# Retiming of the route scatters, weight splits and loads, and the per-step routing work beside the expert loop

A Trainium2 kernel in raw Bass, reviewed for correctness before it was run.

## The reference

~~~python
import numpy as np
import jax
import jax.numpy as jnp
def _softmax(x, axis=-1):
    return jax.nn.softmax(x, axis=axis)
def _gelu(x):
    return jax.nn.gelu(x, approximate=True)
def _silu(x):
    return jax.nn.silu(x)
def _sigmoid(x):
    return jax.nn.sigmoid(x)
def _layernorm(x, axis=-1, eps=1e-05):
    m = jnp.mean(x, axis=axis, keepdims=True)
    v = jnp.var(x, axis=axis, keepdims=True)
    return (x - m) / jnp.sqrt(v + eps)
def _scatter_add(tgt, idx, src, axis=0):
    return tgt.at[idx].add(src)
def _segment_sum(src, seg, n):
    return jax.ops.segment_sum(src, seg, n)
kernel_name = 'mk_cond_resid_d2_seqx_r4_6ac99e'
def setup_inputs(seed: int=0):
    np.random.seed(seed)
    _w = jnp.asarray
    def _rec_inputs():
        import jax
        import jax.numpy as jnp
        _rk = jax.random.key(seed)
        x = -0.000125 + 0.9999 * jax.random.normal(jax.random.fold_in(_rk, 1), (16, 256, 256), jnp.float32)
        _lenS = 256 - jax.random.randint(jax.random.fold_in(_rk, 7), (16,), 0, max(1, 256 // 4) + 1, jnp.int32)
        _lenS2 = 256 - jax.random.randint(jax.random.fold_in(_rk, 8), (16,), 0, max(1, 256 // 4) + 1, jnp.int32)
        cond_1024 = jax.random.uniform(jax.random.fold_in(_rk, 11), (16, 256), jnp.float32, 0.0, 0.999927)
        return (x, cond_1024)
    x, cond_1024 = _rec_inputs()
    def _L0_cond_setup():
        import jax, jax.numpy as jnp
        import numpy as np
        DT = 0.001
        key = jax.random.key(seed)
        k1, k2 = jax.random.split(key)
        inputs = jax.random.normal(k1, (16, 512, 256), dtype=jnp.float32)
        initial_state = jax.random.uniform(k2, (16, 256), dtype=jnp.float32)
        return {'inputs': inputs, 'initial_state': initial_state}
    _L0_cond_all = _L0_cond_setup()
    _L0_cond_in = {k: v for k, v in _L0_cond_all.items() if k in ()}
    del _L0_cond_all
    def _L1_cond_setup():
        import jax, jax.numpy as jnp
        import numpy as np
        D, HS, HE, E, K = (256, 512, 256, 8, 2)
        B, T = (4, 256)
        N_SHARED = 1
        key = jax.random.key(seed)
        ks = jax.random.split(key, 9)
        g = lambda k, shape, s: jax.random.normal(k, shape, jnp.float32) * s
        return {'x': g(ks[0], (B, T, D), 1.0), 't_emb': g(ks[1], (B, D), 1.0), 'router_W': g(ks[2], (2 * D, E), 0.01), 'router_bias': jnp.zeros((E,), jnp.float32), 'w1': g(ks[3], (D, HS), 0.02), 'w3': g(ks[4], (D, HS), 0.02), 'w2': g(ks[5], (HS, D), 0.02), 'W1e': g(ks[6], (E, D, HE), 0.02), 'W2e': g(ks[7], (E, HE, D), 0.02)}
    _L1_cond_all = _L1_cond_setup()
    _L1_cond_in = {k: v for k, v in _L1_cond_all.items() if k in ('router_W', 'router_bias', 'w1', 'w3', 'w2', 'W1e', 'W2e')}
    del _L1_cond_all
    return {'x': x, 'cond_1024': cond_1024, 'L1_cond_router_W': _L1_cond_in['router_W'], 'L1_cond_router_bias': _L1_cond_in['router_bias'], 'L1_cond_w1': _L1_cond_in['w1'], 'L1_cond_w3': _L1_cond_in['w3'], 'L1_cond_w2': _L1_cond_in['w2'], 'L1_cond_W1e': _L1_cond_in['W1e'], 'L1_cond_W2e': _L1_cond_in['W2e']}
def reference(x, cond_1024, L1_cond_router_W, L1_cond_router_bias, L1_cond_w1, L1_cond_w3, L1_cond_w2, L1_cond_W1e, L1_cond_W2e):
    import jax
    import jax.numpy as jnp
    def _L0_cond_ref(inputs, initial_state):
        import jax, jax.numpy as jnp
        import numpy as np
        DT = 0.001
        rates = jax.nn.relu(inputs) * DT
        c = initial_state[:, None, :] + jnp.cumsum(rates, axis=1)
        fl = jnp.floor(c)
        prev = jnp.concatenate([jnp.floor(initial_state)[:, None, :], fl[:, :-1, :]], axis=1)
        spikes = fl - prev
        return spikes / DT
    def _L1_cond_ref(x, t_emb, router_W, router_bias, w1, w3, w2, W1e, W2e):
        import jax, jax.numpy as jnp
        import numpy as np
        D, HS, HE, E, K = (256, 512, 256, 8, 2)
        B, T = (4, 256)
        N_SHARED = 1
        Bb, Tt, C = x.shape
        xf = x.reshape(-1, C)
        tf = jnp.broadcast_to(t_emb[:, None, :], (Bb, Tt, C)).reshape(-1, C)
        N = xf.shape[0]
        shared = jax.nn.silu(xf @ w1) * (xf @ w3) @ w2
        s = jax.nn.sigmoid((jnp.concatenate([xf, tf], axis=-1) @ router_W).astype(jnp.float32))
        sel_scores = s + router_bias
        _, topk_idx = jax.lax.top_k(sel_scores, K)
        s_sel = jnp.take_along_axis(s, topk_idx, axis=1)
        denom = s_sel.sum(axis=1, keepdims=True)
        gates = jnp.where(denom > 1e-09, s_sel / (denom + 1e-09), 1.0 / K).astype(x.dtype)
        combine = jnp.zeros((N, E), x.dtype).at[jnp.arange(N)[:, None], topk_idx].add(gates)
        h = jax.nn.gelu(jnp.einsum('nc,ech->enh', xf, W1e), approximate=False)
        y = jnp.einsum('enh,ehc->enc', h, W2e)
        routed = jnp.einsum('ne,enc->nc', combine, y)
        return ((shared + routed) / (N_SHARED + K)).reshape(Bb, Tt, C)
    x = x + _L0_cond_ref(x, cond_1024)
    x = x + _L1_cond_ref(x, cond_1024, L1_cond_router_W, L1_cond_router_bias, L1_cond_w1, L1_cond_w3, L1_cond_w2, L1_cond_W1e, L1_cond_W2e)
    return x
_drawn_inputs = setup_inputs
def setup_inputs(seed=0):
    import zlib
    import numpy as np
    out = dict(_drawn_inputs(seed))
    spreads = {'L1_cond_router_bias': (0.0, 0.646)}
    factors = {'L1_cond_router_W': 5.024, 'L1_cond_W1e': 4.891, 'L1_cond_W2e': 4.037}
    for name, (base, spread) in spreads.items():
        noise = np.random.default_rng([zlib.crc32(name.encode()), seed]).standard_normal(out[name].shape)
        drawn = base * np.exp(spread * noise) if base else spread * noise
        out[name] = jnp.asarray(drawn.astype(out[name].dtype))
    for name, factor in factors.items():
        out[name] = (out[name] * factor).astype(out[name].dtype)
    return out
~~~

## The kernel before

This version passed the check below.

Parts that the change does not touch are left out, as marked.

~~~python
import concourse.bass as bass
from concourse import mybir
from contextlib import ExitStack
P = 128
T = 256
GT = 512
CHUNK = 1024
STAGE_END = (8, 24, 40, 72)
def build_spiking_moe(nc, x_t, cond_t, router_w, router_b, w_all, out, x_slots, y_rows):
    F32 = mybir.dt.float32
    F32R = mybir.dt.float32r
    I32 = mybir.dt.int32
    ALU = mybir.AluOpType
    ACT = mybir.ActivationFunctionType
    AX = mybir.AxisListType
    CC, _, N = x_t.shape
    C = CC * P
    NB = cond_t.shape[2]
    E = router_b.shape[0]
    NG = N // GT
    NS = NG // 2
    BG = GT // T
    TT = GT // P
    NT = N // P
    ROUTES = NG // 2
    RT = NT // ROUTES
    RB = NB // ROUTES
    SB = 4
    UP_S, EXP = 0, 2 * CHUNK
    SHARED_CHUNKS = EXP // CHUNK
    NCHUNK = SHARED_CHUNKS + E
    SPACE = N + P
    DUMMY = E * SPACE
    STEPS = STAGE_END[-1] // 2
    STAGES = len(STAGE_END)
    PADS = 15
    XR = 4
    UNITS = NT // 2
    YR = 5
    DT = 0.001
    PER_SPIKE = 999.99993896484375
    THIRD = 1.0 / 3.0
    W = BG * (T + 1)
    LONGEST = max(b - a for a, b in zip((0,) + STAGE_END, STAGE_END))
    PS_RANK = 2 * RT * E
    PS_TOTAL = PS_RANK + RT * E
    PS_COND = GT - NB * E
    assert STAGE_END[-1] * P >= 2 * N + E * (P - 1) and NG == 8 and ROUTES == STAGES
    for n, end in enumerate(STAGE_END[:-1]):
        assert end * P <= 2 * (n + 1) * RT * P - E * (P - 1) + P - 1
    ctx = ExitStack()
    with ctx:
        def sb(name, shape, dt=F32):
            return ctx.enter_context(nc.sbuf_tensor(name, shape, dt))
        def sem(name):
            return ctx.enter_context(nc.semaphore(name))
        w_hi = sb("w_hi", [P, NCHUNK * CHUNK], F32R)
        w_lo = sb("w_lo", [P, NCHUNK * CHUNK], F32R)
        w_down = sb("w_down", [P, CHUNK])
        base = sb("base", [P, NT, C])
        w_raw_s = base[:, NT - 4 * SHARED_CHUNKS:NT, :].rearrange("p (k t) c -> p k (t c)", k=SHARED_CHUNKS)
        xg = sb("xg", [P, XR, 2, C])
        w_raw_e = xg[:, :, :, :].rearrange("p (k r) u c -> p k (r u c)", k=2)
# ... lines 64 to 150 left out
        ps = [ctx.enter_context(nc.psum_tensor(f"ps{n}", [P, GT], F32)) for n in range(4)]
        ps_d = [ctx.enter_context(nc.psum_tensor(f"ps_d{n}", [P, GT], F32)) for n in range(2)]
        ps_x, ps_h = [ps[0], ps_d[0]], [ps[2], ps_d[1]]
        ps_r = ctx.enter_context(nc.psum_tensor("ps_r", [P, GT], F32))
        ps_t = ctx.enter_context(nc.psum_tensor("ps_t", [P, GT], F32))
        s_w = [sem(f"w_loaded{n}") for n in range(NCHUNK)]
        s_wneg = sem("minus_w_hi_made")
        s_wlo = [sem(f"w_lo_made{n}") for n in range(NCHUNK)]
        s_small = sem("small_loaded")
        s_cond = sem("cond_loaded")
# ... lines 161 to 187 left out
        s_yidx = sem("y_index_step")
        s_scat = [sem(f"x1_rows_scattered{n}") for n in range(ROUTES)]
        s_dummy = sem("dummy_rows_cleared")
        s_pad = sem("pad_rows_cleared")
# ... lines 192 to 213 left out
        CONSTS, GATE_STEPS, Y_STEPS = 19, 11, 8
# ... lines 215 to 219 left out
        def home_of(g):
            return TT * (NS + g) if g < NS else TT * (g - NS)
        def stage_of(s):
            return sum(2 * s >= end for end in STAGE_END)
        def hid_of(g, b):
            return first_hid[:, b, :] if g == NS and b < 2 else hid[:, b, :]
        block = ctx.enter_context(nc.Block())
        @block.sync
        def _(sp):
            def load_x(g, c):
# ... lines 230 to 235 left out
                sp.dma_start(x1k[n][:, c, :], x_t[c, :, bass.ds(g * GT, GT)]).then_inc(s_x[n][c], 16)
            def load_w(k):
                sp.dma_start(w_raw_s[:, k, :], w_all[:, k * CHUNK:(k + 1) * CHUNK]).then_inc(s_w[k], 16)
            row_of = {}
# ... lines 240 to 253 left out
            def load_tiles(s):
# ... lines 255 to 261 left out
                if s < XR:
                    sp.wait_ge(s_wneg, NCHUNK)
                if s % 2 == 0:
                    load_rows(s)
# ... lines 266 to 280 left out
            load_x(0, 1)
            for k in range(SHARED_CHUNKS):
                load_w(k)
            sp.dma_start(w_down[:, :], w_all[:, NCHUNK * CHUNK:(NCHUNK + 1) * CHUNK]).then_inc(s_wdown, 16)
            sp.dma_start(rw[:, :, :], router_w).then_inc(s_small, 16)
            sp.dma_start(rb[:, :], router_b.partition_broadcast(P)).then_inc(s_small, 16)
            for g in range(1, 4):
                for c in range(CC):
                    load_x(g, c)
            sp.wait_ge(s_const, CONSTS)
            sp.dma_start(x_slots[bass.ds(DUMMY, E * P), :].rearrange("(p t) c -> p t c", p=P),
                         zeros[:, :].unsqueeze(1).to_broadcast([P, E, C])).then_inc(s_dummy, 16)
            for g in range(4, NG):
                for c in range(CC):
                    load_x(g, c)
            for s in range(3):
                load_tiles(s)
            for s in range(STEPS + 3):
                if s >= 3:
                    store_y(s - 3)
                if s + 3 < STEPS:
                    load_tiles(s + 3)
                if s in (PADS, PADS + 1):
                    clear_pads(4 * (s - PADS))
            for u in range(UNITS):
                store_out(u)
            sp.wait_ge(s_out, 16 * UNITS)
        @block.gpsimd
        def _(pool):
            def load_w(k):
                if k >= SHARED_CHUNKS + 2:
                    pool.wait_ge(s_wneg, k - 1)
                nc.gpsimd.dma_start(w_raw_e[:, k % 2, :], w_all[:, k * CHUNK:(k + 1) * CHUNK]).then_inc(s_w[k], 16)
            def add_w(k):
                cols = slice(k * CHUNK, (k + 1) * CHUNK)
                pool.wait_ge(s_wneg, k + 1)
                nc.gpsimd.dma_start(w_lo[:, cols], w_all[:, cols], accum_op=ALU.add).then_inc(s_wlo[k], 16)
            def shared_step(g, n):
                if n in (0, 1, 2, 4):
                    pool.wait_ge(s_up, g * SB + (1, 2, 3, None, 4)[n])
                else:
                    pool.wait_ge(s_down, g * SB + (None, None, None, 1, None, 2, 3, 4)[n])
            def expert_step(s, late):
                if late:
                    pool.wait_ge(s_edn, s - 2)
                else:
                    pool.wait_ge(s_eup, s)
            def scatter(r, first=0, end=RT):
                pool.wait_ge(s_slot, r + 1)
                for t in range(first, end):
                    g = (r * RT + t) // TT
                    if r < 2:
                        shared_step(2 + r, t)
                    else:
                        expert_step(2 + t // 2 if r == 2 else 8 + t, t % 2 == 1)
                    pool.wait_ge(s_xev, 2 * g + 1 + t % TT // 2)
                    for k in range(2):
                        nc.gpsimd.indirect_dma_start(
                            x_slots, bass.IndirectOffsetOnAxis(ap=slot_i[:, k, r * RT + t:r * RT + t + 1], axis=0),
                            base[:, rows_at(g) + t % TT, :], None).then_inc(s_scat[r], 16)
            def gather_y(u):
                par = u % YR
                after(pool, s_comb, u - YR + 1)
                if u == 2:
                    pool.wait_ge(s_down, NS * SB + 2)
                for t in range(2):
                    if 2 * u + t >= 4:
                        shared_step(NS + (2 * u + t - 4) // 8, (2 * u + t - 4) % 8)
                    for k in range(2):
                        nc.gpsimd.indirect_dma_start(
                            yv[par][:, 2 * t + k, :], None, y_rows,
                            bass.IndirectOffsetOnAxis(ap=y_i[:, k, 2 * u + t:2 * u + t + 1], axis=0)
                        ).then_inc(s_yv[par], 16)
            nc.gpsimd.memset(mask[:, :], 1.0).then_inc(s_const, 1)
            nc.gpsimd.memset(by_batch(rates[0])[:, :, 0:1], 0.0).then_inc(s_const, 1)
            nc.gpsimd.memset(by_batch(rates[1])[:, :, 0:1], 0.0).then_inc(s_const, 1)
            pool.wait_ge(s_const, 1)
            nc.gpsimd.memset(by_batch(mask[:, :])[:, :, 0:1], 0.0).then_inc(s_const, 1)
            nc.gpsimd.memset(ident[:, :], 0.0).then_inc(s_const, 1)
            nc.gpsimd.memset(earlier[:, :], 1.0).then_inc(s_const, 1)
            nc.gpsimd.memset(same_e[:, :, :], 1.0).then_inc(s_const, 1)
            nc.gpsimd.memset(zeros[:, :], 0.0).then_inc(s_const, 1)
            nc.gpsimd.memset(member[0][:, :, 0:1], 0.0).then_inc(s_const, 1)
            nc.gpsimd.memset(done_t[:, :], 0.0).then_inc(s_const, 1)
            nc.gpsimd.memset(left[:, :], 0.0).then_inc(s_const, 1)
            nc.gpsimd.memset(shift[:, 0:1], 0.0).then_inc(s_const, 1)
            nc.gpsimd.iota(count[:, :], pattern=[[1, P]], base=0, channel_multiplier=0,
                           allow_small_or_imprecise_dtypes=True).then_inc(s_const, 1)
            nc.gpsimd.iota(count_p[:, :], pattern=[[P, P]], base=0, channel_multiplier=0,
                           allow_small_or_imprecise_dtypes=True).then_inc(s_const, 1)
            nc.gpsimd.iota(first_e[:, :], pattern=[[SPACE, E + 1]], base=0, channel_multiplier=0,
                           allow_small_or_imprecise_dtypes=True).then_inc(s_const, 1)
            nc.gpsimd.iota(back_e[:, :], pattern=[[-1, E]], base=E, channel_multiplier=0,
                           allow_small_or_imprecise_dtypes=True).then_inc(s_const, 1)
            pool.wait_ge(s_const, 16)
            nc.gpsimd.affine_select(out=ident[:, :], in_=ident[:, :], compare_op=ALU.not_equal, fill=1.0,
                                    base=0, pattern=[[-1, P]], channel_multiplier=1).then_inc(s_const, 1)
            nc.gpsimd.affine_select(out=earlier[:, :], in_=earlier[:, :], compare_op=ALU.is_gt, fill=0.0,
                                    base=0, pattern=[[1, P]], channel_multiplier=-1).then_inc(s_const, 1)
            nc.gpsimd.memset(same_e[:, :, 0:1], 0.0).then_inc(s_const, 1)
            for k in range(SHARED_CHUNKS):
                add_w(k)
            load_w(SHARED_CHUNKS)
            load_w(SHARED_CHUNKS + 1)
            for k in range(SHARED_CHUNKS, SHARED_CHUNKS + 4):
                add_w(k)
                load_w(k + 2)
            scatter(0, 0, 4)
            for k in range(SHARED_CHUNKS + 4, NCHUNK):
                add_w(k)
                if k + 2 < NCHUNK:
                    load_w(k + 2)
                scatter(0, 4 + k - SHARED_CHUNKS - 4, 5 + k - SHARED_CHUNKS - 4)
            for r in range(1, ROUTES):
                scatter(r)
            for k in range(NCHUNK):
                pool.wait_ge(s_wlo[k], 16)
            for n in range(2):
                pool.wait_ge(s_yst[n], 16 * STEPS // 2)
            pool.wait_ge(s_ext, STEPS)
            pool.wait_ge(s_gate, GATE_STEPS)
            pool.wait_ge(s_yidx, Y_STEPS)
            for u in range(UNITS):
                gather_y(u)
        @block.scalar
        def _(act_e):
            def make_rates(g, c):
                act_e.wait_ge(s_x[g % 4][c], 16 * (g // 4 + 1))
                after(act_e, s_scan[c], g)
                nc.scalar.activation(by_batch(rates[c])[:, :, 1:T + 1],
                                     x1k[g % 4][:, c, :].rearrange("p (b t) -> p b t", b=BG),
                                     ACT.Relu, scale=DT).then_inc(s_rate[c], 1)
            def round_up(g, c):
                act_e.wait_ge(s_cond, 16)
                act_e.wait_ge(s_scan[c], g + 1)
                after(act_e, s_spike, g)
                for b in range(BG):
                    nc.scalar.activation(by_batch(floors[c])[:, b, :], by_batch(sums[c])[:, b, :], ACT.Identity,
                                         bias=cond[:, c, BG * g + b:BG * g + b + 1]).then_inc(s_int[c], 1)
            def split_w(k):
                act_e.wait_ge(s_w[k], 16)
                raw = w_raw_s[:, k, :] if k < SHARED_CHUNKS else w_raw_e[:, k % 2, :]
                cols = slice(k * CHUNK, (k + 1) * CHUNK)
                nc.scalar.activation(w_hi[:, cols], raw, ACT.Copy)
                nc.scalar.activation(w_lo[:, cols], raw, ACT.Copy, scale=-1.0).then_inc(s_wneg, 1)
            def split(g):
                act_e.wait_ge(s_x1, g + 1)
                after(act_e, s_up, g * SB)
                after(act_e, s_xlo, g)
                nc.scalar.activation(x_hi[:, :, :], x1k[g % 4][:, :, :], ACT.Copy).then_inc(s_xhi, 1)
            def split_first():
                act_e.wait_ge(s_x1, 1)
                for c in range(CC):
                    nc.scalar.activation(x_hi[:, c, :], x1k[0][:, c, :], ACT.Copy).then_inc(
                        s_xhi if c == CC - 1 else s_part, 1)
            def copy_rows(g, r):
                act_e.wait_ge(s_xt, 2 * g + r + 1)
                if g >= NS:
                    act_e.wait_ge(s_scat[(g - NS) // 2], 16 * 2 * RT)
                    act_e.wait_ge(s_base, 2 * (g - NS + 1))
                nc.scalar.activation(base[:, bass.ds(rows_at(g) + 2 * r, 2), :].rearrange("p t c -> p (t c)"),
                                     ps_t[:, :], ACT.Copy).then_inc(s_xev, 1)
            def scores(r):
                act_e.wait_ge(s_lsum, r + 1)
                nc.scalar.activation(score[:, r * RT:(r + 1) * RT, :], logit[:, :, :], ACT.Sigmoid).then_inc(s_score, 1)
# ... lines 446 to 453 left out
            def beside(g, at):
                if g == 0:
                    if at == 0:
                        copy_rows(0, 1)
                        cond_kept()
                    elif at == 1:
                        make_rates(2, 0)
                        make_rates(2, 1)
                    elif at == 2:
                        split_w(2)
                    elif at == 3:
                        round_up(2, 0)
                    elif at == 4:
                        round_up(2, 1)
                    elif at == 5:
                        make_rates(3, 0)
                        make_rates(3, 1)
                    elif at == 7:
                        split(1)
                        copy_rows(1, 0)
                        scores(0)
                        split_w(3)
                        copy_rows(1, 1)
                elif g == 1:
                    if at == 0:
                        round_up(3, 0)
                    elif at == 1:
                        round_up(3, 1)
                    elif at == 3:
                        split_w(4)
                    elif at == 5:
                        make_rates(4, 0)
                        make_rates(4, 1)
                    elif at == 7:
                        split(2)
                        round_up(4, 0)
                        round_up(4, 1)
                        copy_rows(2, 0)
                        split_w(5)
                        copy_rows(2, 1)
                elif g == 2:
                    if at == 0:
                        scores(1)
                    elif at == 2:
                        split_w(6)
                    elif at == 3:
                        make_rates(5, 0)
                        make_rates(5, 1)
                    elif at == 6:
                        copy_rows(3, 0)
                    elif at == 7:
                        split(3)
                        round_up(5, 0)
                        round_up(5, 1)
                        copy_rows(3, 1)
                        split_w(7)
                elif g == 3:
                    if at == 0:
                        split_w(8)
                    elif at == 2:
                        split_w(9)
                    elif at == 4:
                        make_rates(6, 0)
                        make_rates(6, 1)
                    elif at == 5:
                        copy_rows(4, 0)
                    elif at == 7:
                        round_up(6, 0)
                        round_up(6, 1)
                        scores(2)
                        copy_rows(4, 1)
            def shared(g):
                for b in range(SB):
                    if (g, b) != (NS, 0):
                        silu(g, b)
                    if g < NS:
                        beside(g, 2 * b)
                    if g < NS:
                        beside(g, 2 * b + 1)
                    elif b == SB - 1 and g + 1 < NG:
                        split(g + 1)
            def experts_beside(s):
                if s == 0:
                    make_rates(7, 0)
                    make_rates(7, 1)
                    copy_rows(5, 0)
                elif s == 1:
                    copy_rows(5, 1)
                elif s == 2:
                    round_up(7, 0)
                    round_up(7, 1)
                elif s == 4:
                    copy_rows(6, 0)
                elif s == 5:
                    copy_rows(6, 1)
                    scores(3)
                elif s == 7:
                    copy_rows(7, 0)
                elif s == 8:
                    copy_rows(7, 1)
                elif s == 24:
                    split(NS)
            def experts():
                for s in range(STEPS + 3):
                    if s < STEPS:
                        act_e.wait_ge(s_ext, s + 1)
                        after(act_e, s_eup, s - 1)
                        nc.scalar.activation(xt_hi[s % 2].rearrange("p c s -> p (c s)"), ps_x[s % 2][:, :],
                                             ACT.Copy).then_inc(s_exhi, 1)
                    if 1 <= s <= STEPS:
                        act_e.wait_ge(s_eup, s)
                        after(act_e, s_eht, s - 2)
                        nc.scalar.activation(gelu[:, (s - 1) % 2, :], ps[1][:, :], ACT.Gelu).then_inc(s_ege, 1)
                    if 2 <= s <= STEPS + 1:
                        act_e.wait_ge(s_eht, s - 1)
                        after(act_e, s_edn, s - 3)
                        nc.scalar.activation(ht_hi[s % 2].rearrange("p c s -> p (c s)"), ps_h[s % 2][:, :],
                                             ACT.Copy).then_inc(s_ehhi, 1)
                    if 3 <= s:
                        act_e.wait_ge(s_edn, s - 2)
                        after(act_e, s_yst[(s - 3) % 2], 16 * ((s - 3) // 2))
                        nc.scalar.activation(y_sb[:, (s - 3) % 2, :], ps[3][:, :], ACT.Copy).then_inc(s_ey, 1)
                    if s == STEPS + 2:
                        silu(NS, 0)
                    experts_beside(s)
            make_rates(0, 0)
            make_rates(0, 1)
            round_up(0, 0)
            round_up(0, 1)
            split_w(0)
            split_first()
            split_w(1)
            make_rates(1, 0)
            make_rates(1, 1)
            round_up(1, 0)
            copy_rows(0, 0)
            round_up(1, 1)
            for g in range(NS):
                shared(g)
            act_e.wait_ge(s_down, NS * SB)
            experts()
# ... lines 595 to 598 left out
        def _(dve):
# ... lines 600 to 625 left out
            def new_x1(g):
                dve.wait_ge(s_spike, g + 1)
                x1 = x1k[g % 4][:, :, :].rearrange("p c (b t) -> p (c b) t", b=BG)
                nc.vector.scalar_tensor_tensor(x1, all_spikes, PER_SPIKE, x1, ALU.mult, ALU.add).then_inc(s_x1, 1)
            def front_scans(g):
                for c in range(CC):
                    scan(g, c)
# ... lines 633 to 698 left out
            def place(r):
# ... lines 700 to 707 left out
                nc.vector.tensor_scalar(n_i[:, r % 2, :], ps_r[:, PS_TOTAL:PS_TOTAL + E],
                                        P - 1.0 if r == ROUTES - 1 else 0.0, None, ALU.add).then_inc(s_taken, 1)
                yield 0.2
                dve.wait_ge(s_taken, 2 * r + 1)
# ... lines 712 to 720 left out
                yield 0.2
                if r + 1 < ROUTES:
                    dve.wait_ge(s_prefix, r + 1)
                    step_done(nc.vector.tensor_copy(member[(r + 1) % 2][:, :, 0:1], prefix[:, :, RT:RT + 1]))
                    yield 0.2
            def tile_list(n):
                last = n == STAGES - 1
                a, b = (STAGE_END[n - 1] if n > 0 else 0), STAGE_END[n]
                m = b - a
                dve.wait_ge(s_taken, 2 * n + 2)
# ... lines 731 to 857 left out
            def split_first():
                for c in range(CC):
                    if c < CC - 1:
                        dve.wait_ge(s_part, 2 * c + 1)
                    else:
                        dve.wait_ge(s_xhi, 1)
                    nc.vector.tensor_tensor(x_lo[:, c, :], x1k[0][:, c, :], x_hi[:, c, :].bitcast(F32),
                                            ALU.subtract).then_inc(s_xlo if c == CC - 1 else s_part, 1)
            def finish(g):
                dve.wait_ge(s_down, (g + 1) * SB)
                dve.wait_ge(s_xev, 2 * (g + 1))
                if g < NS:
                    dve.wait_ge(s_wneg, SHARED_CHUNKS)
                else:
                    dve.wait_ge(s_scat[g // 2], 16 * 2 * RT)
                for d in range(2):
# ... lines 874 to 877 left out
            def unit(u):
# ... lines 879 to 881 left out
                for k in range(2):
                    if k == 1:
                        dve.wait_ge(s_cmid, u + 1)
                    for t in range(2):
                        tile = base[:, at + t, :]
                        last = nc.vector.scalar_tensor_tensor(tile, yv[par][:, 2 * t + k, :],
                                                              gate[:, k, 2 * u + t:2 * u + t + 1], tile,
                                                              ALU.mult, ALU.add)
                    last.then_inc(s_cmid if k == 0 else s_comb, 1)
            def stream():
                yield from front_scans(1)
                yield from front_over(1, 0)
                yield from front_over(1, 1)
                yield from front_x1(1)
                yield from front_scans(2)
                yield from front_over(2, 0)
                yield from front_over(2, 1)
                yield from front_x1(2)
                yield from keep_logits(0)
                yield from front_scans(3)
                yield from choose(0)
                yield from front_over(3, 0)
                yield from front_over(3, 1)
                yield from place(0)
                yield from front_x1(3)
                yield from front_scans(4)
                yield from front_over(4, 0)
                yield from front_over(4, 1)
                yield from keep_logits(1)
                yield from front_x1(4)
                yield from choose(1)
                yield from place(1)
                yield from tile_list(0)
                yield from front_scans(5)
                yield from front_over(5, 0)
                yield from front_over(5, 1)
                yield from front_x1(5)
                yield from tile_list(1)
                yield from front_scans(6)
                yield from keep_logits(2)
                yield from front_over(6, 0)
                yield from front_over(6, 1)
                yield from choose(2)
                yield from front_x1(6)
                yield from place(2)
                yield from front_scans(7)
                yield from front_over(7, 0)
                yield from front_over(7, 1)
                yield from front_x1(7)
                yield from tile_list(2)
                yield from keep_logits(3)
                yield from choose(3)
                yield from place(3)
                yield from tile_list(3)
                yield from gates()
                yield from y_index()
            aside = stream()
            FILL = ((0.0, 0.7, 2.2, 1.6, 1.6, 1.3, 1.6, 1.4, 3.3),
                    (0.0, 1.1, 1.6, 1.6, 1.2, 1.2, 1.2, 1.2, 4.8),
                    (1.3, 1.6, 1.6, 1.6, 1.6, 1.3, 1.3, 1.3, 5.3),
                    (1.0, 1.3, 1.6, 1.3, 1.6, 1.3, 1.6, 1.6, 4.3))
            EXPERT_FILL = (1.1, 1.6)
            credit = [0.0]
            def beside(us):
                credit[0] += us
                while credit[0] > 0:
                    credit[0] -= next(aside, 9.9)
            def shared(g, fill):
                for b in range(SB):
                    dve.wait_ge(s_act, g * SB + b + 1)
                    after(dve, s_down, g * SB + b + 1 - SB)
                    if g == NS + 1 and b < 2:
                        dve.wait_ge(s_yst[b], 16 * STEPS // 2)
                    nc.vector.tensor_tensor(hid_of(g, b), act[:, b % 2, :], ps[2 * (b % 2) + 1][:, :],
                                            ALU.mult).then_inc(s_hid, 1)
                    fill(g, 2 * b)
                    if b == SB - 1 and g + 1 < NG and g + 1 != NS:
                        split_lo(g + 1)
                    fill(g, 2 * b + 1)
            def fill_early(g, at):
                beside(FILL[g][at + 1])
            def fill_late(g, at):
                if g == 4 and at == 5:
                    unit(0)
                elif g == 4 and at == 7:
                    unit(1)
                    unit(2)
                elif g == 5 and at in (1, 3):
                    unit(3 + at // 2)
                elif g == 5 and at == 5:
# ... lines 972 to 1037 left out
        def _(pe):
# ... lines 1039 to 1064 left out
            def sums_taken(g):
                return 2 * (g // 2)
            def logits(g):
                pe.wait_ge(s_x1, g + 1)
                after(pe, s_lsum, g // 2)
# ... lines 1070 to 1075 left out
                last.then_inc(s_logit, 1)
            def to_rows(g, r):
                pe.wait_ge(s_x1, g + 1)
                after(pe, s_xev, 2 * g + r)
# ... lines 1080 to 1084 left out
                last.then_inc(s_xt, 1)
            def ranks(r):
                pe.wait_ge(s_prefix, r + 1)
                after(pe, s_taken, 2 * r)
# ... lines 1089 to 1101 left out
            def shared(g):
# ... lines 1103 to 1109 left out
                if g == 0:
                    to_rows(0, 1)
                    cond_products()
                    logits(0)
                    w_ready(1)
                up(g, 2)
# ... lines 1116 to 1118 left out
                if g in (1, 2):
                    ranks(g - 1)
                elif g == 3:
                    to_rows(4, 0)
                up(g, 3)
                if g == 2:
                    to_rows(3, 0)
                elif g == 3:
                    logits(5)
                down(g, 1)
                if g == 1:
                    logits(2)
                elif g == 2:
                    to_rows(3, 1)
                elif g == 3:
                    to_rows(4, 1)
                down(g, 2)
                if g == 0:
                    logits(1)
                    to_rows(1, 0)
                elif g == 1:
                    to_rows(2, 0)
                elif g == 2:
                    logits(4)
                down(g, 3)
                if g == 0:
                    to_rows(1, 1)
                elif g == 1:
                    to_rows(2, 1)
                    logits(3)
            weights_of = {}
            def load_experts(s):
                if s == 0 or stage_of(s - 1) < stage_of(s):
                    pe.wait_ge(s_list, stage_of(s) + 1)
                _, loaded = nc.values_load_multi_w_load_instructions(
                    exp_i[0:1, 2 * s:2 * s + 4], engines=[mybir.EngineType.PE],
                    min_val=0, max_val=(E - 1) * CHUNK)
                for n in range(4):
                    weights_of[2 * s + n] = loaded[n]
                    weights_of.pop(2 * (s - 5) + n, None)
            def products(bank, hi, lo, s, first):
                for u in range(2):
                    e = weights_of[2 * s + u]
                    for c in range(CC):
                        col = e + (EXP + first + c * C)
                        last = three(bank[:, u * C:(u + 1) * C], hi[:, c, u * P:(u + 1) * P],
                                     lo[:, c, u * P:(u + 1) * P], w_hi[:, bass.ds(col, C)],
                                     w_lo[:, bass.ds(col, C)], c == 0, c == CC - 1)
                return last
            def to_channels(s):
                pe.wait_ge(s_xg[s % XR], 32 * (s // XR + 1))
                after(pe, s_exlo, s - 1)
                for u in range(2):
                    for c in range(CC):
                        last = nc.tensor.transpose(ps_x[s % 2][:, c * 2 * P + u * P:c * 2 * P + (u + 1) * P],
                                                   xg[:, s % XR, u, c * P:(c + 1) * P], ident[:, :])
                last.then_inc(s_ext, 1)
            def experts_beside(s):
                if s == 0:
                    to_rows(5, 0)
                    ranks(2)
                elif s == 1:
                    to_rows(5, 1)
                elif s == 3:
                    to_rows(6, 0)
                    logits(6)
                elif s == 4:
                    to_rows(6, 1)
                    logits(7)
                elif s == 6:
                    to_rows(7, 0)
                    ranks(3)
                elif s == 7:
                    to_rows(7, 1)
            def experts():
                for k in range(SHARED_CHUNKS, NCHUNK):
                    w_ready(k)
                pe.wait_ge(s_hid, NS * SB)
                for s in range(STEPS + 3):
                    if s % 2 == 0 and s < STEPS:
                        load_experts(s)
                    if s == 1:
                        pe.wait_ge(s_base, 2 * NS)
                    if s < STEPS:
                        to_channels(s)
                    if 1 <= s <= STEPS:
                        pe.wait_ge(s_exlo, s)
                        after(pe, s_ege, s - 1)
                        products(ps[1], xt_hi[(s - 1) % 2], xt_lo[(s - 1) % 2], s - 1, 0).then_inc(s_eup, 1)
                    if 2 <= s <= STEPS + 1:
                        pe.wait_ge(s_ege, s - 1)
                        after(pe, s_ehlo, s - 3)
                        for u in range(2):
                            for m in range(CC):
                                last = nc.tensor.transpose(ps_h[s % 2][:, m * 2 * P + u * P:m * 2 * P + (u + 1) * P],
                                                           gelu[:, s % 2, u * C + m * P:u * C + (m + 1) * P],
                                                           ident[:, :])
                        last.then_inc(s_eht, 1)
                    if s == STEPS + 2:
                        pe.wait_ge(s_xlo, NS + 1)
                        pe.wait_ge(s_ege, STEPS)
                        up(NS, 0, (0,))
                    if 3 <= s:
                        pe.wait_ge(s_ehlo, s - 2)
                        after(pe, s_ey, s - 3)
                        products(ps[3], ht_hi[(s - 3) % 2], ht_lo[(s - 3) % 2], s - 3, CC * C).then_inc(s_edn, 1)
                    if s == STEPS + 2:
                        up(NS, 0, (1,))
                    experts_beside(s)
            pe.wait_ge(s_const, CONSTS)
            to_rows(0, 0)
            for g in range(NS):
                shared(g)
            experts()
            pe.wait_ge(s_ey, STEPS)
            for g in range(NS, NG):
                shared(g)
def kernel(**inputs):
# ... lines 1237 to 1242 left out
    CC = C // P
    N = B * seq
    w1, w3, w2 = f["L1_cond_w1"], f["L1_cond_w3"], f["L1_cond_w2"]
    w1e, w2e = f["L1_cond_W1e"], f["L1_cond_W2e"]
    E = w1e.shape[0]
# ... lines 1248 to 1267 left out
    aps = [nc.dram_tensor(n, a.shape, mybir.dt.from_np(a.dtype), kind="ExternalInput").ap() for n, a in arrays.items()]
    out = nc.dram_tensor("out", (N, C), F32, kind="ExternalOutput").ap()
    slots = E * (N + P) + E * P
    x_slots = nc.dram_tensor("x_slots", (slots, C), F32, kind="Internal").ap()
    y_rows = nc.dram_tensor("y_rows", (STAGE_END[-1] * P, C), F32, kind="Internal").ap()
# ... lines 1273 to 1276 left out
~~~

## The change

The change shifts when side work runs beside the shared groups and the expert steps. Row scatters for routes 0 and 1 start half a group earlier, and whole half-routes alternate with the weight loads, whose splits on the scalar engine also move up. In the expert phase the transposes, logits, ranks, scores and round-ups are spread over later steps, and the scans of group 7 run before `place(2)`. The aim is that no engine stands waiting for routing results that are not ready yet, with the arithmetic unchanged.

~~~diff
--- before.py
+++ after.py
@@ -329,11 +329,11 @@
                 pool.wait_ge(s_slot, r + 1)
                 for t in range(first, end):
                     g = (r * RT + t) // TT
                     if r < 2:
-                        shared_step(2 + r, t)
+                        shared_step(1 + r + (t + 4) // 8, (t + 4) % 8)
                     else:
-                        expert_step(2 + t // 2 if r == 2 else 8 + t, t % 2 == 1)
+                        expert_step((3 if r == 2 else 10) + t // 2, t % 2 == 1)
                     pool.wait_ge(s_xev, 2 * g + 1 + t % TT // 2)
                     for k in range(2):
                         nc.gpsimd.indirect_dma_start(
                             x_slots, bass.IndirectOffsetOnAxis(ap=slot_i[:, k, r * RT + t:r * RT + t + 1], axis=0),
@@ -381,18 +381,23 @@
             for k in range(SHARED_CHUNKS):
                 add_w(k)
             load_w(SHARED_CHUNKS)
             load_w(SHARED_CHUNKS + 1)
-            for k in range(SHARED_CHUNKS, SHARED_CHUNKS + 4):
+            for k in range(SHARED_CHUNKS, SHARED_CHUNKS + 3):
                 add_w(k)
                 load_w(k + 2)
             scatter(0, 0, 4)
-            for k in range(SHARED_CHUNKS + 4, NCHUNK):
+            add_w(SHARED_CHUNKS + 3)
+            load_w(SHARED_CHUNKS + 5)
+            scatter(0, 4, RT)
+            for k in range(SHARED_CHUNKS + 4, SHARED_CHUNKS + 6):
                 add_w(k)
-                if k + 2 < NCHUNK:
-                    load_w(k + 2)
-                scatter(0, 4 + k - SHARED_CHUNKS - 4, 5 + k - SHARED_CHUNKS - 4)
-            for r in range(1, ROUTES):
+                load_w(k + 2)
+            scatter(1, 0, 4)
+            for k in range(SHARED_CHUNKS + 6, NCHUNK):
+                add_w(k)
+            scatter(1, 4, RT)
+            for r in range(2, ROUTES):
                 scatter(r)
             for k in range(NCHUNK):
                 pool.wait_ge(s_wlo[k], 16)
             for n in range(2):
@@ -498,30 +503,30 @@
                         split_w(6)
                     elif at == 3:
                         make_rates(5, 0)
                         make_rates(5, 1)
+                    elif at == 5:
+                        split_w(7)
                     elif at == 6:
                         copy_rows(3, 0)
                     elif at == 7:
                         split(3)
                         round_up(5, 0)
                         round_up(5, 1)
                         copy_rows(3, 1)
-                        split_w(7)
+                        split_w(8)
                 elif g == 3:
-                    if at == 0:
-                        split_w(8)
-                    elif at == 2:
+                    if at == 2:
                         split_w(9)
                     elif at == 4:
                         make_rates(6, 0)
                         make_rates(6, 1)
                     elif at == 5:
                         copy_rows(4, 0)
                     elif at == 7:
                         round_up(6, 0)
+                        scores(2)
                         round_up(6, 1)
-                        scores(2)
                         copy_rows(4, 1)
             def shared(g):
                 for b in range(SB):
                     if (g, b) != (NS, 0):
@@ -538,17 +543,16 @@
                     make_rates(7, 1)
                     copy_rows(5, 0)
                 elif s == 1:
                     copy_rows(5, 1)
-                elif s == 2:
+                elif s == 3:
                     round_up(7, 0)
                     round_up(7, 1)
-                elif s == 4:
                     copy_rows(6, 0)
                 elif s == 5:
                     copy_rows(6, 1)
+                elif s == 6:
                     scores(3)
-                elif s == 7:
                     copy_rows(7, 0)
                 elif s == 8:
                     copy_rows(7, 1)
                 elif s == 24:
@@ -922,10 +926,10 @@
                 yield from front_over(6, 0)
                 yield from front_over(6, 1)
                 yield from choose(2)
                 yield from front_x1(6)
+                yield from front_scans(7)
                 yield from place(2)
-                yield from front_scans(7)
                 yield from front_over(7, 0)
                 yield from front_over(7, 1)
                 yield from front_x1(7)
                 yield from tile_list(2)
@@ -1175,22 +1179,23 @@
                 last.then_inc(s_ext, 1)
             def experts_beside(s):
                 if s == 0:
                     to_rows(5, 0)
-                    ranks(2)
                 elif s == 1:
                     to_rows(5, 1)
+                    ranks(2)
                 elif s == 3:
                     to_rows(6, 0)
+                elif s == 4:
                     logits(6)
-                elif s == 4:
+                elif s == 5:
+                    logits(7)
                     to_rows(6, 1)
-                    logits(7)
                 elif s == 6:
                     to_rows(7, 0)
+                elif s == 8:
+                    to_rows(7, 1)
                     ranks(3)
-                elif s == 7:
-                    to_rows(7, 1)
             def experts():
                 for k in range(SHARED_CHUNKS, NCHUNK):
                     w_ready(k)
                 pe.wait_ge(s_hid, NS * SB)
~~~

## The check

The check is the build for the chip, then a run in the instruction-level simulator with its race detector on. The run must end, and the outputs must be finite and agree with the reference within bounds. The ways it can end:

A. it passes
B. a data race: two accesses to the same memory (SBUF, PSUM or DRAM) that nothing orders, a PSUM bank conflict among them
C. a semaphore race: a wait that different increments can meet, or an increment or clear that is not ordered with a wait and can change what the wait sees
D. deadlock or hang: instructions wait on each other for ever, whether the build finds the cycle, the simulator stops, or the run times out
E. NaN or inf turns up in an output or on the way
F. wrong values: finite, but they differ from the reference by more than the check allows
G. a read of memory that was never written or still holds another tile's data, or an access out of bounds
H. the build refuses the kernel: no space, an operand or instruction that the hardware rules do not allow, or a check of the builder such as low-precision accumulation
I. the chip stops the program with an error

## The review, before the run

**Weight chain (Pool and ACT).**
- `split_w` still runs in order 0 to 9, so the `s_wneg` counts keep their meaning. `load_w(7)`, `load_w(8)` and `load_w(9)` wait for 6, 7 and 8, which frees the right half of `w_raw_e`.
- `split_w(7)` now sits after `silu(2,2)`. Its load follows `scatter(0,0,4)`, which needs `s_up` 8, `s_down` 8, `s_xev` 2 and `s_slot` 1.
- `place(0)` precedes `choose(1)` in the DVE stream. PE runs `ranks(1)` before `up(2,3)`, so `place(0)` comes before the DVE's product (2,3). There is no cycle.
- `split_w(8)` needs `scatter(0,4,RT)`, with `s_up` 11 and `s_down` 9, both available by then. `split_w(9)` needs nothing of route 1.
- `copy_rows(4,0)` needs `s_scat[0]` at 256, and all 16 DMAs of route 0 now precede `add_w(6)`. Safe.

**Scatter pacing.** Route 2 ends at `s_eup` 6 and `s_edn` 4, for tiles from step 12. Route 3 ends at 13 and 11, for tiles from step 20. Both leave room. Source rows are guarded by `s_xev` before the scatter and by `s_scat` before reuse.

**Order of counts.** `to_rows` and `copy_rows` keep the same sequence, so `s_xt` and `s_xev` stay unambiguous. `scores(2)` between the two round-ups needs only `keep_logits(2)`, which precedes `front_over(6,0)`.

**`ps_r` bank.** PE order remains `ranks(2)`, `logits(6)`, `logits(7)`, `ranks(3)`, with the same `s_prefix`, `s_taken` and `s_lsum` guards. No new bank conflict is visible.

**Group 7 and route 2.** `front_scans(7)` takes the slot where `place(2)` stood. It needs ACT step 0, which does not need the low part of step 0. `place(2)` now needs PE step 1, but `front_x1(6)` and two scans separate it from `choose(2)`. This is plausible. `front_over(7)` now needs ACT step 3, hence the DVE's low part of x for step 2 and of h for tile 0. That margin is thinner than before.

**Least trusted: `ranks(3)`, moved from PE step 6 to step 8.** The DVE program order is fixed by `credit` and the yields. Neither `FILL` nor `EXPERT_FILL` changed. Swapping `place(2)` and `front_scans(7)` leaves the sum of costs before `choose(3)` the same, so `choose(3)` and `place(3)` stay where they were in DVE order.

- Upper bound from the old version: PE waited `s_prefix` 4 at the end of step 6, before `to_channels(7)`. It passed, so the prefix of `choose(3)` was issued before the DVE's x low part of step 7 (call it xlo(7)). It also came before the h low part of tile 5 (hlo(5)), which needs PE step 7.
- Lower bound now: `place(3)` reads `ps_r` after `ranks(3)`, at the end of PE step 8. To get there PE executes `pe.wait_ge(s_exlo, s)`, which is 8 and means xlo(7), and `pe.wait_ge(s_ehlo, s - 2)`, which is 6 and means hlo(5).
- `yield from choose(3)` is followed at once by `yield from place(3)`. The prefix lies before xlo(7), yet the wait of `place(3)` must now lie after both xlo(7) and hlo(5).
- If a fill of 1.1 or 1.6 sits between xlo(7) and hlo(5), as the two `EXPERT_FILL` entries suggest, short chunks such as `yield 0.2` cannot hold `place(3)` back that far.

In that case DVE waits in `place(3)` for `ranks(3)`, and PE in step 7 or 8 waits for `s_exlo` or `s_ehlo` from DVE. ACT and the tile loads stop behind them. Only a costly tail of `choose` after the prefix, or fills placed wholly after the h part, would save it. Those lines are not shown.

Numerics, shapes and dtypes are untouched, and nothing new is read before it is written.

A 27%, B 4%, C 2%, D 62%, E 1%, F 2%, G 1%, H 1%, I 0%.
Forecast: D

## The result

The version deadlocked.

~~~text
DeadlockException: Deadlock detected!
simulate(): machine quiescent with 8 timeline(s) still parked — deadlock:
  core 0 I-1661: parked on SemWait { wait: SyncWait { sync_type: semaphore, id: 158, ant_name: Some("slots_made"), wait_mode: sem_ge_imm, wait_value: Some(4), wait_reg: None }, receive_overhead_ns: 8 }
  core 0 I-2317: parked on SemWait { wait: SyncWait { sync_type: semaphore, id: 181, ant_name: Some("exp_up_done"), wait_mode: sem_ge_imm, wait_value: Some(8), wait_reg: None }, receive_overhead_ns: 4 }
  core 0 I-3299: parked on SemWait { wait: SyncWait { sync_type: semaphore, id: 156, ant_name: Some("ranks_summed"), wait_mode: sem_ge_imm, wait_value: Some(4), wait_reg: None }, receive_overhead_ns: 7 }
  core 0 I-3301: parked on DeviceAcquire { device: Engine { engine: DVE, component: WAIT_STAGE }, role: OTHER, parts: DeviceParts { mask: 65535, mode: 0 } }
  core 0 I-3303: parked on DeviceAcquire { device: Engine { engine: DVE, component: WAIT_STAGE }, role: OTHER, parts: DeviceParts { mask: 65535, mode: 0 } }
  core 0 I-3305: parked on DeviceAcquire { device: Engine { engine: DVE, component: WAIT_STAGE }, role: OTHER, parts: DeviceParts { mask: 65535, mode: 0 } }
  core 0 I-466: parked on SemWait { wait: SyncWait { sync_type: semaphore, id: 187, ant_name: Some("exp_y_copied"), wait_mode: sem_ge_imm, wait_value: Some(6), wait_reg: None }, receive_overhead_ns: 0 }
  core 0 I-5074: parked on SemWait { wait: SyncWait { sync_type: semaphore, id: 180, ant_name: Some("exp_x_lo_made"), wait_mode: sem_ge_imm, wait_value: Some(8), wait_reg: None }, receive_overhead_ns: 12 }
  Core 0: PE waits for DVE, DVE waits for PE.
  Core 0: PE is stuck at I-5074 (EventSemaphore, just before kernel.py:1044): exp_x_lo_made (Sem180) is 7 and must be >= 8. DVE I-3306 (TensorTensor, kernel.py:994) would add 1, but comes 4 instructions after I-3299, where DVE is stuck; 28 more instructions would add to it.
  Core 0: DVE is stuck at I-3299 (TensorTensor, kernel.py:706): ranks_summed (Sem156) is 3 and must be >= 4. PE I-5181 (Matmult, kernel.py:1096) would add 1, but comes 55 instructions after I-5074, where PE is stuck.
  Core 0: SP is stuck at I-466 (DMACopy, kernel.py:272): exp_y_copied (Sem187) is 5 and must be >= 6. ACT I-2324 (Activation, kernel.py:579) would add 1, but comes 5 instructions after I-2317, where ACT is stuck; 30 more instructions would add to it.
[cut]
~~~

## The repair

A later version passed the same check. Against the failing version:

~~~diff
--- before.py
+++ after.py
@@ -927,20 +927,23 @@
                 yield from front_over(6, 1)
                 yield from choose(2)
                 yield from front_x1(6)
                 yield from front_scans(7)
                 yield from place(2)
                 yield from front_over(7, 0)
                 yield from front_over(7, 1)
                 yield from front_x1(7)
                 yield from tile_list(2)
+                yield 0.8
                 yield from keep_logits(3)
+                yield 2.4
                 yield from choose(3)
+                yield 2.4
                 yield from place(3)
                 yield from tile_list(3)
                 yield from gates()
                 yield from y_index()
             aside = stream()
             FILL = ((0.0, 0.7, 2.2, 1.6, 1.6, 1.3, 1.6, 1.4, 3.3),
                     (0.0, 1.1, 1.6, 1.6, 1.2, 1.2, 1.2, 1.2, 4.8),
                     (1.3, 1.6, 1.6, 1.6, 1.6, 1.3, 1.3, 1.3, 5.3),
                     (1.0, 1.3, 1.6, 1.3, 1.6, 1.3, 1.6, 1.6, 4.3))
~~~

## Why

The fault is a cycle between two in-order instruction streams: PE was given `ranks(3)` later, while the DVE wait for it stayed early.

**The DVE stream.** `yield from choose(3)` is followed by `yield from place(3)`. DVE is stuck at I-3299 (kernel.py:706), which lies in `place`. `ranks_summed` is 3 and must be 4. `ranks` runs once for each r, and the missing increment is a PE Matmult at kernel.py:1096, inside `ranks`, so this is `place(3)` waiting for `ranks(3)`. Four instructions further on comes I-3306, the TensorTensor that would take `exp_x_lo_made` from 7 to 8.

**The PE stream.** PE is stuck at I-5074, where that semaphore must be at least 8. In the listing, the first PE line to ask for 8 is `pe.wait_ge(s_exlo, s)` with s = 8, because `to_channels(8)` asks only for 7. ACT agrees. It waits for `exp_up_done` 8, which is `act_e.wait_ge(s_eup, s)` at s = 8, and five instructions later it would make the sixth output copy, which also belongs to s = 8. I-5181, the matmul of `ranks(3)`, comes 55 instructions after I-5074, since the change put `ranks(3)` under `elif s == 8:` in `experts_beside`, at the end of that step.

So DVE waits for `ranks(3)`, which stands behind PE's wait for the eighth low part. That low part stands behind DVE's wait. ACT, SP (`exp_y_copied`) and the wait for `slots_made` 4, which matches `scatter(3)` on Pool, stop as a consequence.

Before the change `ranks(3)` stood at the end of step 6, where PE had needed only `s_exlo` 6. Swapping `place(2)` and `front_scans(7)` does not alter the total cost before `choose(3)`, and `FILL` and `EXPERT_FILL` did not change. The DVE wait therefore stayed where it was while its producer moved two steps back.

**The repair.** It adds `yield 0.8`, `yield 2.4` and `yield 2.4` before `place(3)`. In `credit[0] -= next(aside, 9.9)` these spend credit without emitting an instruction, so they act at build time and not as a delay at run time. Together they push `place(3)` back by 5.6 units of fill. If each entry of `EXPERT_FILL = (1.1, 1.6)` is spent once per step, that is about two steps, the distance `ranks(3)` had moved.

This is a cure, since the wait now stands behind the low parts that PE needs first. It is a cure by calibration: nothing in the code shown ties the position of `place(3)` to the step of `ranks(3)`.

All three yields stand before `place(3)`, and only the first two also delay `choose(3)`. Whether less than 5.6 would do is not settled, nor is the position of the sixth h low part, which PE also needs in step 8. The other retimings (scatters, weight splits and loads, scores, the scan swap) are unchanged in the version that passed and are not the cause.

A smaller change to try, not run, is to put `ranks(3)` at the end of step 7. The failing run shows PE getting through step 7 with DVE in this same order.

## On a chip

Yes, it would hang. The Trainium skill's page "TensorE: Matmul & The Clock Gate" gives VectorE a strict FIFO and says matmuls stay in program order, so neither stream can step past its wait. The page "Debugging Trainium Hangs" lists unsatisfiable semaphore waits as a cause of hangs, and an execute timeout would follow.

## The review in hindsight

The review was right in letter and in place. The deciding step was to fix the DVE order as unchanged ("`choose(3)` and `place(3)` stay where they were in DVE order"). It then set the old position of `ranks(3)`, before `to_channels(7)`, against what the end of step 8 demands, namely `s_exlo` 8. The stuck wait is exactly that one.

One point was left conditional. The old version was used to bound only the prefix of `choose(3)`, so the review still needed a fill between the low part of x for step 7 and the low part of h for tile 5 to trap `place(3)`. The run shows the wait of `place(3)` already four instructions ahead of the eighth x low part, so `s_exlo` alone closes the cycle. It also allowed for PE stopping in step 7, and PE got through that step. The DVE expert loop and the costs yielded in `choose`, which bear on both points, are among the lines left out.

## What to carry to other kernels

When a producer is moved later on one in-order engine, find the consumer's wait in the other engine's instruction order. Check that everything the producer's engine must first receive from that other engine, directly or through a third one, is issued ahead of that wait. In a kernel that interleaves side work by a cost budget, the order is fixed when the kernel is built, so moving work on one engine may call for moving its partner on the other. Swapping two items of a budgeted stream does not shift the items after them.
